# A change to a kernel

A Trainium2 kernel in raw Bass. Each change is traced through the code before it is run; then its result is given, and at the end why.

## The inputs

From the reference program:

~~~python
kernel_name = 'mk_macaron_d1_jaxref_r8_d07b52'
~~~

The reference program's inputs, by name, type and shape:

~~~text
L0_attn_x: float32 [4, 1024, 128]
L0_attn_w_qkv: float32 [128, 384]
L0_attn_w_proj: float32 [128, 128]
L0_ffn_router_w: float32 [128, 14]
L0_ffn_rms_w: float32 [14, 128]
L0_ffn_w1: float32 [14, 128, 256]
L0_ffn_w2: float32 [14, 256, 128]
L0_ffn_rms_w_s: float32 [2, 128]
L0_ffn_w1_s: float32 [2, 128, 256]
L0_ffn_w2_s: float32 [2, 256, 128]
~~~

## The kernel

This version passes the check below. Parts that the changes do not touch are left out, as marked.

~~~python
import math
from contextlib import ExitStack
import concourse.bass as bass
import numpy as np
from concourse import mybir
from concourse.alu_op_type import AluOpType as ALU
F32 = mybir.dt.float32
BF16 = mybir.dt.bfloat16
U32 = mybir.dt.uint32
I32 = mybir.dt.int32
ACT = mybir.ActivationFunctionType
AXX = mybir.AxisListType.X
P = 128
BATCH, SEQ, D = 4, 1024, 128
HEADS, DH = 16, 8
HID = 256
E_ROUTED, E_SHARED = 14, 2
EXPERTS = E_ROUTED + E_SHARED
LN_EPS, RMS_EPS, GATE_EPS = 1e-5, 1.1920929e-07, 1e-9
TILES = BATCH * SEQ // P
BT = SEQ // P
CT = 4
CHUNK = CT * P
# ... lines 24 to 30 stand in the diff
GC = CHUNKS // GROUPS
TOP_K = 2
RTILES = (TOP_K * GT * P + E_ROUTED * (P - 1)) // P
PAIRS = (RTILES + 1) // 2
RTILES = 2 * PAIRS
RS = 16
UNROLL = 4
LOOPS = (5, 2)
ROUTED = GROUPS * PAIRS
BLOCK = 4
BLOCKS = GT // BLOCK
MOVES = TOP_K * GT
MOVE_SEMS = 2
SCATTERS, GATHERS = (0, 1, 4, 5), (2, 3, 6, 7)
GH = 4
UNITS = HEADS // GH
PARTS = 3
TERMS = PARTS * PARTS * DH
PASS1_ROWS = TERMS + PARTS
PASS2_ROWS = PASS1_ROWS + PARTS
HALF = 512
VW = DH + 1
# ... lines 53 to 57 left out
def first_pass_banks():
    banks = []
    for it in range(BT):
        if it >= 4:
            banks += [([(h, it, 0, HALF)], 0) for h in range(GH)]
        width = P * (it % 4 + 1)
        each = {1: 4, 2: 2, 3: 1, 4: 1}[it % 4 + 1]
        for h0 in range(0, GH, each):
# ... lines 66 to 72 left out
assert sum(BANKS_IN) == NB
# ... lines 74 to 81 left out
BODY_STEPS = ([(0, 0, s) for s in range(TURN, NS)] + [(0, g, s) for g in range(1, UNITS) for s in range(NS)]
# ... lines 83 to 99 left out
NEXT_BATCHS = ("xn0", "xn1", "q0", "q1", "k0", "k1", "v0", "v1")
START = [(0, 0, 0, n) for n in (*NEXT_BATCHS, "max")]
USES = [(db, g, s, n) for db, g, s in BODY_STEPS for n in uses_at(g, s)]
USES_LAST = [(db, g, s, n) for db, g, s in LAST_STEPS for n in uses_at(g, s)
             if n not in NEXT_BATCHS and (g, s, n) != (UNITS - 1, 8, "max")]
END = [(1, 0, 1, "o1"), (1, 0, 2, "att0"), (1, 0, 3, "att1"), (1, 0, 4, "proj0"), (1, 0, 5, "proj1")]
def numbered(uses, g, s, db=0):
    return [(i, n) for i, (d, ug, us, n) in enumerate(uses) if (d, ug, us) == (db, g, s)]
SHARED_FIRST = NH
# ... lines 109 to 125 stand in the diff
STATS_AT = [7, 8, 9, 10]
NORM_TILES = BT // len(STATS_AT)
NORMED_IN = [3, 3, 2]
def build(nc, x, x_rows, w_qkv, w_proj, router_w, rms_w, w1, w2, rms_w_s, w1_s, w2_s, alibi, out):
    ctx = ExitStack()
    with ctx:
        def sb(name, shape, dt=F32):
            return ctx.enter_context(nc.sbuf_tensor(name, shape, dt))
        def sem(name):
            return ctx.enter_context(nc.semaphore(name))
        xs = sb("xs", [P, TILES, D])
        w12 = sb("w12", [P, EXPERTS, 2 * HID])
        w1s = w12[:, :, 0:HID]
        w2s = w12[:, :, HID:2 * HID].rearrange("p e (c d) -> p e c d", d=D)
        wr = sb("wr", [P, E_ROUTED])
        rms_rows = sb("rms_rows", [EXPERTS, D])
        rms_cols = sb("rms_cols", [P, EXPERTS])
        wqkv = sb("wqkv", [P, 3 * D])
        wproj = sb("wproj", [P, D])
# ... lines 145 to 158 left out
        xT2 = [sb(f"xT{i}", [P, CHUNK]) for i in range(2)]
        work = sb("work", [P, 2 * RING, CHUNK])
        th = [work[:, i, :] for i in range(RING)]
        uu = [work[:, RING + i, :] for i in range(RING)]
        mx8 = sb("mx8", [P, GT, 8])
        ix8 = sb("ix8", [P, GT, 8], U32)
        ixf = sb("ixf", [P, GT, TOP_K])
        chosen = sb("chosen", [P, E_ROUTED, GT], BF16)
        posf = sb("posf", [P, TOP_K, GT])
        pos = [sb(f"pos{i}", [P, TOP_K, GT], U32) for i in range(GROUPS)]
# ... lines 169 to 174 left out
        gates = [sb(f"gates{i}", [P, TOP_K, GT]) for i in range(GROUPS)]
        xld = [sb(f"xld{i}", [P, 2, D]) for i in range(2)]
        xTp = [sb(f"xTp{i}", [P, 2 * P]) for i in range(2)]
        ysb = [sb(f"ysb{i}", [P, 2, D]) for i in range(2)]
# ... lines 179 to 188 left out
        def table(*dims, rows=P):
            at = taken[0]
            taken[0] += int(np.prod(dims))
            assert taken[0] <= 4 * SEQ
            flat = region_a[0:rows, :, :].rearrange("p a n -> p (a n)")[:, at:taken[0]]
# ... lines 194 to 199 left out
        hot = table(TOP_K, GT, E_ROUTED)
        seen = table(E_ROUTED, GT)
        rank = table(E_ROUTED, GT)
        picked = table(TOP_K, GT, E_ROUTED)
        more_than = table(E_ROUTED, GT)
        ended = table(RTILES, E_ROUTED, rows=1)
        xn = region_a[:, 0, :].rearrange("p (t d) -> p t d", d=D)
# ... lines 207 to 209 left out
        att = region_b[:, 0, :].rearrange("p (t d) -> p t d", d=D)
        attT = region_b[:, 1, :]
        rest = region_b[:, 2, :]
        vst = region_b[:, 3, :].rearrange("p (t d) -> p t d", d=D)
        xh = region_b.rearrange("p a (t d) -> p (a t) d", d=D)
        def xh_tile(t):
            return xh[:, (t + GT) % TILES, :]
        got = [region.rearrange("p a (k t d) -> p (a k t) d", d=D, k=2).rearrange(
            "p (k t) d -> p k t d", k=TOP_K) for region in (region_a, region_c)]
        def got_rows(f, r, k, t):
            if f == 0 and r == 0:
                return xh[:, GT * (1 - t // BT) + BT * k + t % BT, :]
            return got[r][:, k, t, :]
        more_xT = region_a.rearrange("p a n -> p (a n)")[:, taken[0]:taken[0] + 2 * CHUNK]
        assert taken[0] + 2 * CHUNK <= 4 * SEQ
        w12c = [region_c[:, i, :].rearrange("p (a f) -> p a f", a=2) for i in range(UNROLL)]
        qp = sb("qp", [P, PARTS, SEQ], BF16)
        kp_f = sb("kp", [P, PARTS * SEQ // 2])
        kp = kp_f[:, :].bitcast(BF16).rearrange("p (c n) -> p c n", n=SEQ)
        vaug = sb("vaug", [P, BT, HEADS, VW])
        oT = [sb(f"oT{i}", [P, HALF]) for i in range(2)]
        xT = [xT2[0][:, :], xT2[1][:, :], more_xT[:, 0:CHUNK], more_xT[:, CHUNK:2 * CHUNK],
              kp_f[:, 0:CHUNK], kp_f[:, CHUNK:2 * CHUNK], oT[0][:, :], oT[1][:, :]]
        late_rows = region_c[:, :, :].rearrange("p a n -> p (a n)").bitcast(BF16).rearrange(
            "p (a h n) -> p a h n", a=2, h=GH)[0:PASS2_ROWS]
        qs = [sb(f"qs{g}", [PASS2_ROWS, GH, SEQ], BF16) for g in range(UNITS - 1)] + [late_rows[:, 0]]
        ks = [sb(f"ks{g}", [PASS2_ROWS, GH, SEQ], BF16) for g in range(UNITS - 1)] + [late_rows[:, 1]]
        ONES_ROWS = 16 * 2 * (UNITS - 1)
        pT = [[work[:, 4 * i + 2 * j:4 * i + 2 * j + 2, :] for j in range(2)] for i in range(2)]
        nmax = [sb(f"nmax{i}", [P, GH, BT]) for i in range(2)]
        nmax1 = sb("nmax_late_keys", [P, GH, 4])
        mrest = sb("mrest", [GH * BT, P])
        mp = sb("mp", [GH * BT, PARTS, P], BF16)
        rden = sb("rden", [P, 4, GH])
        al = kp_f[:, 0:SEQ]
        al_rest = vaug[:, :, :, :].rearrange("p t h c -> p (t h c)")[:, 0:SEQ]
        ap = qp
        sorted_x = [nc.dram_tensor(f"sorted_x{i}", [RTILES * P, D], F32, kind="Internal").ap()
                    for i in range(GROUPS)]
        sorted_y = [nc.dram_tensor(f"sorted_y{i}", [RTILES * P, D], F32, kind="Internal").ap()
                    for i in range(GROUPS)]
        q_scr = nc.dram_tensor("q_scr", [5, DH, HEADS, SEQ], BF16, kind="Internal").ap()
        k_scr = nc.dram_tensor("k_scr", [PARTS, DH, HEADS, SEQ], BF16, kind="Internal").ap()
        a_scr = nc.dram_tensor("a_scr", [PARTS, HEADS, SEQ], BF16, kind="Internal").ap()
        m_scr = nc.dram_tensor("m_scr", [2, PARTS, GH, BT, P], BF16, kind="Internal").ap()
        banks = ctx.enter_context(nc.psum_tensor("banks", [P, 8, 512], F32))
        ps_h = [banks[:, i, :] for i in range(RING)]
        ps_y = [banks[:, 4 + i, :] for i in range(2)]
# ... lines 258 to 263 left out
        ps_o = banks[:, 6, :]
# ... lines 265 to 277 left out
        ffn = []
        for f in range(2):
# ... lines 280 to 293 left out
            o.acc = sem(f"f{f}_shared_added")
# ... lines 295 to 304 left out
            ffn.append(o)
# ... lines 306 to 319 left out
        s_pw = sem("a_parts_written")
        s_rows = [sem(f"a_rows_loaded{g}") for g in range(UNITS)]
# ... lines 322 to 332 left out
        s_oz = sem("a_output_bank_zeroed")
# ... lines 334 to 336 left out
        def _(sp):
            def load_batch(b):
                sp.dma_start(xs[:, b * BT:(b + 1) * BT, :], x[:, b * BT:(b + 1) * BT, :]).then_inc(s_x[b], 16)
            sp.dma_start(al[0:HEADS, :], alibi).then_inc(s_al, 16)
            for b in range(GT // BT):
                load_batch(b)
            for dst, src in ((wr[:, :], router_w),
# ... lines 344 to 347 left out
                sp.dma_start(dst, src).then_inc(s_wsh, 16)
            for b in range(GT // BT, BATCH):
                load_batch(b)
            def fill(i):
                for at in range(0, RTILES, TILES):
                    n = min(TILES, RTILES - at)
                    sp.dma_start(sorted_x[i][at * P:(at + n) * P, :], x_rows[0:n * P, :]).then_inc(s_fill[i], 16)
            fill(0)
            for dst, src in ((w1s[:, 0:E_ROUTED, :], w1.rearrange("e d f -> d e f")),
                             *[(w2s[:, 0:E_ROUTED, c, :], w2[:, c * P:(c + 1) * P, :].rearrange(
                                 "e p d -> p e d")) for c in range(2)]):
                sp.dma_start(dst, src).then_inc(s_wrt, 16)
            fill(1)
            for dst, src in ((wqkv[:, :], w_qkv), (wproj[:, :], w_proj)):
                sp.dma_start(dst, src).then_inc(s_wat, 16)
            def constant_rows():
                sp.wait_ge(s_c, 1)
                for g in range(UNITS - 1):
                    for rows in (qs[g][TERMS:PASS1_ROWS], ks[g][PASS1_ROWS:PASS2_ROWS]):
                        sp.dma_start(rows.rearrange("p h (c n) -> p (h c) n", n=P),
                                     onesb[0:PARTS, :].unsqueeze(1).to_broadcast([PARTS, GH * BT, P])
                                     ).then_inc(s_ones, 16)
            def write_bias():
                sp.wait_ge(s_alp, 1)
                sp.dma_start(a_scr.rearrange("c h n -> h c n"), ap[0:HEADS, :, :]).then_inc(s_alw, 16)
                sp.wait_ge(s_alw, 16)
                for g in range(UNITS - 1):
                    bias_rows(g)
# ... lines 376 to 395 stand in the diff
                sp.dma_start(m_scr[g % 2].rearrange("c h t p -> (h t) c p"), mp[:, :, :]).then_inc(s_mw, 16)
                sp.wait_ge(s_mw, 16 * u + 16)
                sp.dma_start(qs[g][PASS1_ROWS:PASS2_ROWS, :, :],
                             m_scr[g % 2].rearrange("c h t p -> c h (t p)")).then_inc(s_mrow, 16)
            def rows_of(b, g, before):
                sp.wait_ge(s_pv, 2 + (before * UNITS + g + 1) * NS)
                load_rows(g)
            def pairs(f):
                o = ffn[f]
                def load(r, i, k):
                    q0 = r * PAIRS + k
                    if k >= 2 or r:
                        sp.wait_ge(o.pt, UNROLL * i + q0 - 1)
                    rows = sorted_x[r].rearrange("(j t p) d -> j p t d", p=P, t=2)
                    sp.dma_start(xld[q0 % 2][:, :, :], rows[bass.ds(UNROLL * i + k, 1)].rearrange(
                        "j p t d -> (j p) t d")).then_inc(o.xl[q0 % 2], 16)
                for r in range(GROUPS):
                    for s, count in moved(MOVES * SCATTERS[GROUPS * f + r], MOVES):
                        sp.wait_ge(s, count)
                    load(r, 0, 0)
                    load(r, 0, 1)
                    with sp.Fori(0, LOOPS[r]) as i:
                        for k in range(UNROLL):
                            load(r, i, k + 2)
                    for k in range(UNROLL * LOOPS[r] + 2, PAIRS):
                        load(r, 0, k)
# ... lines 422 to 429 stand in the diff
            sp.wait_ge(s_ones, ONES_ROWS)
            for rows in (qs[UNITS - 1][TERMS:PASS1_ROWS], ks[UNITS - 1][PASS1_ROWS:PASS2_ROWS]):
                sp.dma_start(rows, ks[0][PASS1_ROWS:PASS2_ROWS, :, :]).then_inc(s_alr, 16)
            bias_rows(UNITS - 1)
            load_rows(UNITS - 1)
            with sp.Fori(0, BATCH - 1) as b:
                max_rows(b, 1)
                max_rows(b, 2)
                write_parts(b + 1)
# ... lines 439 to 444 left out
            for g in range(1, UNITS):
                max_rows(BATCH - 1, g)
            pairs(1)
            for t in range(0, TILES, BLOCK):
                sp.wait_ge(ffn[1].add, t // BLOCK + 1)
                sp.dma_start(out[:, t:t + BLOCK, :], xs[:, t:t + BLOCK, :]).then_inc(s_out, 16)
            sp.wait_ge(s_out, 16 * (TILES // BLOCK))
        @block.gpsimd
        def _(pool):
# ... lines 454 to 482 left out
            def powers(t0, n, rms):
                v = slice(t0, t0 + n)
                w = slice(0, n)
# ... lines 486 to 503 left out
            def ffn_norms(f):
                o = ffn[f]
                for b in range(BATCH):
# ... lines 507 to 513 left out
                    for c in range(b * BT // CT, (b + 1) * BT // CT):
                        for t in range(c * CT, (c + 1) * CT):
# ... lines 516 to 518 left out
            def scatter(f, r):
                o = ffn[f]
                pool.wait_ge(o.pos, r + 1)
                pool.wait_ge(s_fill[r], 16 * -(-RTILES // TILES))
                for t in range(GT):
                    for k in range(TOP_K):
                        n = MOVES * SCATTERS[GROUPS * f + r] + TOP_K * t + k
# ... lines 526 to 530 left out
            def gather(f, r, first=0, end=MOVES):
                o = ffn[f]
# ... lines 533 to 535 left out
                for t in range(GT):
                    for k in range(TOP_K):
                        if not first <= TOP_K * t + k < end:
                            continue
                        n = MOVES * GATHERS[GROUPS * f + r] + TOP_K * t + k
# ... lines 541 to 545 left out
            def split(src, parts, tmp, n):
                nc.gpsimd.tensor_tensor(parts[:n, 0, :], src[:n, :], one[:n, :].to_broadcast([n, SEQ]), ALU.mult)
                pool.drain()
                nc.gpsimd.tensor_tensor(tmp[:n, :], src[:n, :], parts[:n, 0, :], ALU.subtract)
# ... lines 550 to 553 left out
            def values(b):
                v = vst[:, :, :].rearrange("p t (h d) -> p t h d", d=DH)
                for jt in range(BT):
                    if not isinstance(b, int):
                        pool.wait_ge(s_pv, 2 + b * UNITS * NS - (BT - 1 - jt))
                    nc.gpsimd.tensor_tensor(vaug[:, jt, :, 0:DH], v[:, jt, :, :],
                                            one[:, :].unsqueeze(2).to_broadcast([P, HEADS, DH]),
# ... lines 561 to 565 left out
            def make_parts(b, base, names):
                at = {n: i for i, (_, _, _, n) in enumerate(names)}
                pool.wait_ge(s_free, base + at["q1"] + 2)
                pool.wait_ge(s_pw, 128 * b)
# ... lines 570 to 578 left out
            nc.gpsimd.memset(vaug[:, :, :, DH:VW], 1.0)
# ... lines 580 to 586 left out
            with pool.Fori(0, BATCH - 1) as b:
                norm(b + 1)
                make_parts(b + 1, len(START) + b * len(USES), USES)
                pool.wait_ge(s_free, 2 + len(START) + b * len(USES) + [u[3] for u in USES].index("v1"))
# ... lines 591 to 597 left out
        def _(act):
            def transposed(f, i):
                o = ffn[f]
                act.wait_ge(o.xt, i + 1)
                nc.scalar.activation(xT[i], ps_t[i % 2], ACT.Copy).then_inc(o.xts, 1)
            def exps(f, r):
                act.wait_ge(ffn[f].lgs, r + 1)
                nc.scalar.activation(ex[:, :, :], below[:, :, :], ACT.Exp).then_inc(ffn[f].ex, 1)
            def run_ffn(f, prologue=False):
                o = ffn[f]
                shared = SHARED_OF[f]
                late, late_units = shared + ROUTED, NH * CHUNKS - shared
                def tanh(n):
                    act.wait_ge(o.h, n + 1)
                    nc.scalar.activation(th[n % RING], ps_h[n % RING], ACT.Tanh, scale=0.5).then_inc(o.t, 1)
# ... lines 613 to 615 left out
                for c in range(GC, CHUNKS):
                    transposed(f, c)
                for n in range(SHARED_FIRST, shared):
# ... lines 619 to 621 left out
                def bring(r, i, k):
                    q0 = r * PAIRS + k
                    act.wait_ge(o.pt, UNROLL * i + q0 + 1)
                    act.wait_ge(o.h, shared + UNROLL * i + q0 - 1)
                    nc.scalar.activation(xTp[q0 % 2][:, :], ps_tp[q0 % 2][:, 0:2 * P],
                                         ACT.Copy).then_inc(o.pe, 1)
                def pair_tanh(r, i, k):
                    q0 = r * PAIRS + k
                    act.wait_ge(o.h, shared + UNROLL * i + q0 + 1)
                    nc.scalar.activation(th[q0 % 2], ps_h[q0 % 2], ACT.Tanh, scale=0.5).then_inc(o.t, 1)
                def out_rows(r, i, k):
                    q0 = r * PAIRS + k
                    act.wait_ge(o.used, RING + shared + UNROLL * i + q0 + 1)
                    act.wait_ge(o.ys[q0 % 2], 16 * (UNROLL // 2 * i + q0 // 2 + 1))
                    nc.scalar.activation(ysb[q0 % 2].rearrange("p t d -> p (t d)"),
                                         ps_y[q0 % 2][:, 0:2 * D], ACT.Copy).then_inc(o.ye, 1)
                def store(r, i, k):
                    q0 = r * PAIRS + k
                    act.wait_ge(o.ye, 2 + UNROLL * i + q0 + 1)
                    rows = sorted_y[r].rearrange("(j t p) d -> j p t d", p=P, t=2)
                    act.dma_start(rows[bass.ds(UNROLL * i + k, 1)].rearrange("j p t d -> (j p) t d"),
                                  ysb[q0 % 2][:, :, :]).then_inc(o.ys[q0 % 2], 16)
                for r in range(GROUPS):
# ... lines 645 to 654 left out
                    for k in range(UNROLL * LOOPS[r], PAIRS):
# ... lines 656 to 661 left out
                        if prologue and r == GROUPS - 1 and k in PROLOGUE_PAIRS:
                            use(None, 0, PROLOGUE_PAIRS.index(k), START[PROLOGUE_PAIRS.index(k)][3])
                for m in range(late_units):
                    tanh(late + m)
# ... lines 666 to 668 left out
            def use(b, base, i, name):
# ... lines 670 to 672 left out
                cols = slice(j * 512, (j + 1) * 512)
# ... lines 674 to 680 left out
                elif name[:-1] == "q":
                    ins = nc.scalar.activation(qf[:, cols], ps_m, ACT.Copy, scale=DH ** -0.5)
# ... lines 683 to 690 left out
            def output(u, ih):
                act.wait_ge(s_pv, 2 + u * NS + LAST_OF_HALF[ih] + 1)
                nc.scalar.activation(oT[ih][:, :], ps_o, ACT.Copy).then_inc(s_ot, 1)
            def steps(b0, span, uses):
                base = len(START) + b0 * len(USES)
                before = []
                for db, g, s in span:
                    b = b0 + db
                    u = b * UNITS + g
# ... lines 700 to 720 left out
            run_ffn(0, True)
# ... lines 722 to 725 left out
            output(BATCH * UNITS - 1, 1)
# ... lines 727 to 730 left out
            run_ffn(1)
        @block.vector
        def _(dve):
            for f in range(2):
                dve.drain().then_inc(ffn[f].u, RING)
                dve.drain().then_inc(ffn[f].used, RING)
                dve.drain().then_inc(ffn[f].ye, 2)
                for i in range(2):
                    dve.drain().then_inc(ffn[f].ys[i], 16)
# ... lines 740 to 753 left out
            def batch_stats(f, b):
                statistics(b * BT, BT, b * BT)
                dve.drain().then_inc(ffn[f].mv, 1)
            def chunk_normed(f, c):
                b = c * CT // BT
                dve.wait_ge(ffn[f].rr, b + 1 if b < POOLS_BATCH else b)
                for t in range(c * CT, (c + 1) * CT):
                    nc.vector.tensor_scalar(xh_tile(t), xs[:, t, :], mv[:, t, 0:1], rr[:, t:t + 1],
                                            ALU.subtract, ALU.mult)
                dve.drain().then_inc(ffn[f].xh, 1)
            def add_part(f, r, i):
                j, k = i // TOP_K, i % TOP_K
                for s, count in moved(MOVES * GATHERS[GROUPS * f + r] + TOP_K * BLOCK * j, TOP_K * BLOCK):
                    dve.wait_ge(s, count)
                dve.drain()
                for t in range(BLOCK * j, BLOCK * (j + 1)):
                    rows = xs[:, r * GT + t, :]
                    nc.vector.scalar_tensor_tensor(rows, got_rows(f, r, k, t), gates[r][:, k, t:t + 1],
                                                   rows, ALU.mult, ALU.add)
                if k == TOP_K - 1:
                    dve.drain().then_inc(ffn[f].add, 1)
            def run_ffn(f, prologue=False):
                o = ffn[f]
                shared = SHARED_OF[f]
                late, late_units = shared + ROUTED, NH * CHUNKS - shared
                def by_tile(a):
                    return a.rearrange("p e t -> p t e")
                def choose(r, part):
# ... lines 782 to 806 left out
                    if part == 4:
                        dve.drain()
                        nc.vector.tensor_copy(ixf[:, :, :], ix8[:, :, 0:TOP_K])
                        dve.drain()
                        for j in range(TOP_K):
# ... lines 812 to 820 left out
                def place(r, part):
# ... lines 822 to 844 left out
                    if part == 2:
# ... lines 846 to 852 left out
                        for j in range(TOP_K):
# ... lines 854 to 873 left out
                        nc.vector.reciprocal(gates[r][:, 0, :], esum[:, :])
                        dve.drain()
                        nc.vector.tensor_tensor(gates[r][:, 1, :], gates[r][:, 0, :], ex[:, :, E_ROUTED],
                                                ALU.mult)
                def activations(n, slot):
                    dve.wait_ge(o.t, n + 1)
                    nc.vector.scalar_tensor_tensor(uu[slot], th[slot], 1.0, ps_h[slot],
                                                   ALU.add, ALU.mult).then_inc(o.u, 1)
                def add_shared(c, n):
# ... lines 883 to 889 stand in the diff
                    activations(n, n % RING)
                choose(0, 0)
                for n in range(SHARED_FIRST):
                    choose(0, n + 1)
                    shared_activations(n)
                for part in range(5):
                    place(0, part)
                add_shared(0, SHARED_FIRST)
                for c in range(POOLS_CHUNKS.stop, CHUNKS):
                    chunk_normed(f, c)
                for n in range(SHARED_FIRST, shared):
                    if n in CHOOSE_AT:
                        choose(1, CHOOSE_AT.index(n))
                    if n in PLACE_AT:
                        place(1, PLACE_AT.index(n))
                    if f == 0 and n == SCALE_FROM:
                        dve.wait_ge(s_wrt, 48)
                    shared_activations(n)
                    if f == 0 and n >= SCALE_FROM:
                        scale_weights(range(2 * (n - SCALE_FROM), min(2 * (n - SCALE_FROM + 1), E_ROUTED)))
                    if n % NH == 1 and n // NH > 1:
                        add_shared(n // NH - 1, (n // NH) * NH)
                add_shared(shared // NH - 1, shared)
                def pair_weights(r, i, k):
# ... lines 914 to 917 left out
                    dve.wait_ge(o.used, RING + shared + UNROLL * i + q0 - UNROLL + 1)
                    for a in range(2):
                        last = nc.vector.tensor_copy(w12c[q0 % UNROLL][:, a:a + 1, :],
                                                     w12[:, bass.ds(es[a], 1), :])
                    last.then_inc(o.w1, 1)
                def pair_activations(r, i, k):
                    q0 = r * PAIRS + k
                    dve.wait_ge(o.used, RING + shared + UNROLL * i + q0 - 1)
                    activations(shared + UNROLL * i + q0, q0 % 2)
                for r in range(GROUPS):
# ... lines 928 to 933 left out
                    for k in range(UNROLL * LOOPS[r], PAIRS):
                        pair_activations(r, 0, k)
                        if k + UNROLL - 1 < PAIRS:
                            pair_weights(r, 0, k + UNROLL - 1)
                        if r == GROUPS - 1:
                            for i in range(len(ADD_AT[f])):
                                if ADD_AT[f][i] == k:
                                    add_part(f, 0, i)
                        if prologue and r == GROUPS - 1 and k in STATS_PAIRS:
                            at = STATS_PAIRS.index(k) * BT // len(STATS_PAIRS)
                            statistics(at, BT // len(STATS_PAIRS), at)
                            if k == STATS_PAIRS[-1]:
# ... lines 946 to 965 stand in the diff
            def normed(b, first=0, n=BT):
                if first == 0:
                    dve.wait_ge(s_rr, b + 1)
                for t in range(first, first + n):
                    nc.vector.tensor_scalar(xn[:, t, :], xs[:, bass.ds(b * BT + t, 1), :],
                                            mv[:, t, 0:1], rstd[:, t:t + 1], ALU.subtract, ALU.mult)
                if first + n == BT:
                    dve.drain().then_inc(s_xn, 1)
            def reduce_bank(u, parity, n):
                pieces, half = BANKS[n]
                h0, it, _, w = pieces[0]
                dst = (nmax1[:, h0:h0 + len(pieces), it - 4] if half
                       else nmax[parity][:, h0:h0 + len(pieces), it])
                dve.wait_ge(s_b1, u * NB + n + 1)
                nc.vector.tensor_reduce(
                    dst, ps_1[n % 2][:, 0:len(pieces) * w].rearrange("p (h j) -> p h j", j=w),
# ... lines 982 to 987 left out
            def use(b, base, i, g, name, u_next):
# ... lines 989 to 991 left out
                if name == "max":
                    if u_next is not None:
                        dve.wait_ge(s_mw, 16 * u_next)
                    m = ps_m[0:GH * BT, 0:P]
# ... lines 996 to 1003 left out
                elif name[0] == "o":
                    ih = int(name[1])
                    gg = g if ih == 0 else (g - 1) % UNITS
                    v = ps_m.rearrange("p (t h c) -> p t h c", t=4, h=GH)
                    nc.vector.reciprocal(rden[:, :, :], v[:, :, :, DH])
                    dve.drain()
                    nc.vector.tensor_tensor(
                        att[:, 4 * ih:4 * ih + 4, gg * GH * DH:(gg + 1) * GH * DH
                            ].rearrange("p t (h d) -> p t h d", d=DH),
                        v[:, :, :, 0:DH], rden[:, :, :].unsqueeze(3).to_broadcast([P, 4, GH, DH]),
                        ALU.mult).then_inc(s_free, 1)
                else:
                    rows = xs[:, bass.ds(b * BT + 4 * int(name[-1]), 4), :]
                    nc.vector.tensor_tensor(rows, ps_m.rearrange("p (t d) -> p t d", t=4), rows,
                                            ALU.add).then_inc(s_free, 1)
            def first_parts(kind, part):
                src, parts = (qf, qp) if kind == "q" else (kf, kp)
                if part == 0:
                    if kind == "q":
                        dve.wait_ge(s_alw, 16)
                    dve.wait_ge(s_free, [u[3] for u in START].index(kind + "1") + 2)
                    nc.vector.tensor_copy(parts[:, 0, :], src[:, :])
                if part == 1:
                    nc.vector.tensor_tensor(rest[:, :], src[:, :], parts[:, 0, :], ALU.subtract)
# ... lines 1028 to 1034 left out
            def steps(b0, span, uses, last=False):
                base = len(START) + b0 * len(USES)
                before = []
                for db, g, s in span:
                    b = b0 + db
                    u = b * UNITS + g
                    banks_now, ahead = banks_at(s)
                    if last and g + ahead >= UNITS:
# ... lines 1043 to 1049 left out
                    if g == 0 and s in STATS_AT and not last:
                        at = STATS_AT.index(s) * NORM_TILES
# ... lines 1052 to 1054 left out
                    if g == 1 and s < len(NORMED_IN) and not last:
                        normed(b + 1, sum(NORMED_IN[:s]), NORMED_IN[s])
                    for i in range(TOP_K * BLOCKS):
                        if not uses and s == STEPS_ADD_AT[i]:
                            add_part(0, 1, i)
                    if last and g == 1 and s == 0:
                        batch_stats(1, 0)
                        batch_stats(1, 1)
                    if last and g == 2 and s < GC:
# ... lines 1064 to 1067 left out
                    if last and g == 3 and s == 0:
# ... lines 1069 to 1085 left out
            bias_parts()
            dve.wait_ge(s_rmsT, 1)
            dve.wait_ge(s_wsh, 16 * 6)
            nc.vector.tensor_copy(rms_cols[:, :], ps_t[0][:, 0:EXPERTS])
            dve.drain()
            scale_weights(range(E_ROUTED, EXPERTS))
            dve.drain().then_inc(s_wready, 1)
            for c in range(GC):
                chunk_normed(0, c)
            for b in range(GT // BT, BATCH):
# ... lines 1096 to 1109 stand in the diff
            steps(BATCH - 1, LAST_STEPS, USES_LAST, True)
            for i, (_, _, _, name) in enumerate(END):
                use(BATCH - 1, len(START) + (BATCH - 1) * len(USES) + len(USES_LAST), i, 0, name, None)
            dve.drain()
            batch_stats(1, BATCH - 1)
            run_ffn(1)
        @block.tensor
        def _(pe):
            mm = nc.tensor.matmul
            pe.wait_ge(s_id, 1)
# ... lines 1120 to 1123 left out
            def transposes(f, c):
                o = ffn[f]
# ... lines 1126 to 1131 left out
                for t in range(CT):
                    last = nc.tensor.transpose(ps_t[c % 2][:, t * P:(t + 1) * P],
                                               xh_tile(c * CT + t), ident[:, :])
                last.then_inc(o.xt, 1)
            def logits(f, c):
                pe.wait_ge(ffn[f].xts, c + 1)
                if c == GC:
                    pe.wait_ge(ffn[f].lgs, 1)
                for t in range(CT):
                    at = (c * CT + t) * RS
                    last = mm(ps_l[:, at:at + E_ROUTED], xT[c][:, t * P:(t + 1) * P],
                              wr[:, :], start=True, stop=True)
                last.then_inc(ffn[f].lg, 1)
# ... lines 1145 to 1150 left out
            def run_ffn(f, prologue=False):
                o = ffn[f]
                shared = SHARED_OF[f]
                late, late_units = shared + ROUTED, NH * CHUNKS - shared
                def hidden(n, x_from):
                    pe.wait_ge(o.u, n + 1)
                    e, half = HALVES[(n if n < shared else n - late) % NH]
                    mm(ps_h[n % RING], w1s[:, e, half * P:(half + 1) * P], x_from,
                       start=True, stop=True).then_inc(o.h, 1)
                def product(n):
                    m = n if n < shared else n - late + shared
# ... lines 1162 to 1172 stand in the diff
                    last.then_inc(o.used, 1)
                def ranks(r):
                    pe.wait_ge(o.cho, r + 1)
                    if r:
                        pe.wait_ge(o.pos, r)
                    c = chosen[:, :, :].rearrange("p e t -> p (e t)")
                    w = E_ROUTED * GT
                    mm(ps_r[:, 0:w], tri[:, :], c, start=True, stop=True)
                    mm(ps_r[:, 256:256 + w], onesb[:, :], c, start=True, stop=True).then_inc(o.cnt, 1)
# ... lines 1182 to 1184 left out
                for n in range(2):
                    hidden(n, xT[n // NH])
                for n in range(SHARED_FIRST):
                    if n + 2 < SHARED_FIRST:
                        hidden(n + 2, xT[(n + 2) // NH])
                    product(n)
                for c in range(GC, CHUNKS):
                    if c == RANKS_CHUNK[f]:
                        ranks(0)
                    if c == GC + 1:
                        pe.wait_ge(o.acc, 1)
# ... lines 1196 to 1198 left out
                logits(f, CHUNKS - 1)
                for n in range(SHARED_FIRST, SHARED_FIRST + 2):
                    hidden(n, xT[n // NH])
                for n in range(SHARED_FIRST, shared):
                    if n + 2 < shared:
                        hidden(n + 2, xT[(n + 2) // NH])
                    product(n)
                    if n == RANKS_AT:
                        ranks(1)
                def pair_transposes(r, i, k):
# ... lines 1209 to 1212 left out
                    for t in range(2):
                        last = nc.tensor.transpose(ps_tp[q0 % 2][:, t * P:(t + 1) * P], xld[q0 % 2][:, t, :],
                                                   ident[:, :])
                    last.then_inc(o.pt, 1)
                def pair_hidden(r, i, k):
# ... lines 1218 to 1220 left out
                    pe.wait_ge(o.u, RING + shared + UNROLL * i + q0 - 1)
                    for half in range(2):
                        for a in range(2):
                            at = (2 * half + a) * P
                            last = mm(ps_h[q0 % 2][:, at:at + P],
                                      w12c[q0 % UNROLL][:, a, half * P:(half + 1) * P],
                                      xTp[q0 % 2][:, a * P:(a + 1) * P], start=True, stop=True)
                    last.then_inc(o.h, 1)
                def pair_products(r, i, k):
                    q0 = r * PAIRS + k
                    pe.wait_ge(o.ye, UNROLL * i + q0 + 1)
                    pe.wait_ge(o.u, RING + shared + UNROLL * i + q0 + 1)
                    for a in range(2):
                        for half in range(2):
                            at = (2 * half + a) * P
                            last = mm(ps_y[q0 % 2][:, a * D:(a + 1) * D], uu[q0 % 2][:, at:at + P],
                                      w12c[q0 % UNROLL][:, a, HID + half * D:HID + (half + 1) * D],
                                      start=(half == 0), stop=(half == 1))
                    last.then_inc(o.used, 1)
# ... lines 1240 to 1242 left out
                pe.wait_ge(o.u, RING + shared)
                pe.wait_ge(o.acc, shared // NH)
                for r in range(GROUPS):
# ... lines 1246 to 1252 left out
                            pair_products(r, i, k)
                    for k in range(UNROLL * LOOPS[r], PAIRS):
                        if k + 2 < PAIRS:
                            pair_transposes(r, 0, k + 2)
                        if k + 1 < PAIRS:
                            pair_hidden(r, 0, k + 1)
                        elif r == GROUPS - 1:
                            hidden(late, xT[shared // NH])
                            hidden(late + 1, xT[shared // NH])
# ... lines 1262 to 1274 stand in the diff
                    pe.wait_ge(s_rows[g], 16 * 2 * PARTS * (b + 1))
                    if g == UNITS - 1:
                        pe.wait_ge(s_alr, 16 * (UNITS + 2))
                pe.wait_ge(s_red, u * NB + n + 1)
                for j, (h, it, j0, w) in enumerate(pieces):
                    dst = ps_1[n % 2][:, j * w:(j + 1) * w]
                    diagonal = j0 + w == (it + 1) * P
                    last = mm(dst, qs[g][0:PASS1_ROWS, h, it * P:(it + 1) * P],
                              ks[g][0:PASS1_ROWS, h, j0:j0 + w], start=True, stop=not diagonal)
                    if diagonal:
                        last = mm(dst[:, w - P:w], identb[:, :], maskb[:, :], start=False, stop=True)
                last.then_inc(s_b1, 1)
            def scores(u, g, s, pair):
                jt, i0, w, ih = STEPS[s]
                pe.wait_ge(s_e, u * 2 * NS + 2 * s + pair + 1)
                for j in range(2):
                    h = 2 * pair + j
                    diagonal = i0 == jt * P
                    last = mm(ps_s[pair][:, j, 0:w], ks[g][:, h, jt * P:(jt + 1) * P],
                              qs[g][:, h, i0:i0 + w], start=True, stop=not diagonal)
                    if diagonal:
                        last = mm(ps_s[pair][:, j, 0:P], maskb[:, :], identb[:, :], start=False, stop=True)
                last.then_inc(s_s, 1)
            def weigh(u, b, g, s):
# ... lines 1299 to 1304 left out
                for h in range(GH):
                    last = mm(ps_o[32 * h:32 * h + VW, i0 - HALF * ih:HALF],
                              vaug[:, jt, g * GH + h, :], pT[s % 2][h // 2][:, h % 2, 0:w],
                              start=(jt == 0), stop=(s == LAST_OF_HALF[ih]))
                last.then_inc(s_pv, 1)
            def use(b, base, i, name, u, g):
                kind, j = (name, 0) if name == "max" else (name[:-1], int(name[-1]))
                cols = slice(512 * j, 512 * (j + 1))
# ... lines 1313 to 1319 left out
                if kind in ("xn", "att"):
                    src = xn if kind == "xn" else att
                    for t in range(4):
                        last = nc.tensor.transpose(ps_m[:, t * P:(t + 1) * P], src[:, 4 * j + t, :],
                                                   ident[:, :])
                elif kind in ("q", "k"):
                    at = 0 if kind == "q" else D
                    last = mm(ps_m, wqkv[:, at:at + D], xnT[:, cols], start=True, stop=True)
                elif kind in ("v", "proj"):
                    src, w = (xnT, wqkv[:, 2 * D:]) if kind == "v" else (attT, wproj[:, :])
                    for t in range(4):
                        last = mm(ps_m[:, t * D:(t + 1) * D], src[:, (4 * j + t) * P:(4 * j + t + 1) * P], w,
                                  start=True, stop=True)
                elif kind == "max":
                    last = nc.tensor.transpose(ps_m[0:GH * BT, 0:P],
                                               nmax[g % 2][:, :, :].rearrange("p h t -> p (h t)"), ident[:, :])
                else:
                    for t in range(4):
                        last = nc.tensor.transpose(ps_m[:, t * P:(t + 1) * P], oT[j][:, t * P:(t + 1) * P],
                                                   ident[:, :])
                last.then_inc(s_use, 1)
            def steps(b0, span, uses, last=False):
                base = len(START) + b0 * len(USES)
                for db, g, s in span:
                    b = b0 + db
                    u = b * UNITS + g
                    s1, g1 = (s + 1, g) if s + 1 < NS else (0, (g + 1) % UNITS)
                    u1 = u if s + 1 < NS else u + 1
                    more = not (last and g == UNITS - 1 and s == NS - 1)
                    todo, ahead = banks_at(s)
                    if last and g + ahead >= UNITS:
                        todo = []
                    gb, bb = (g + ahead) % UNITS, b + (g + ahead) // UNITS
# ... lines 1353 to 1363 left out
                        first_pass(u + ahead, bb, gb, n)
                    for i, name in numbered(uses, g, s, db):
                        if name == "max":
                            use(0, base, i, name, u + 1, g + 1)
                        elif name in ("o0", "o1"):
                            use(0, base, i, name, u if name == "o0" else u - 1, 0)
                        else:
                            use(b + 1, base, i, name, 0, 0)
                    weigh(u, b, g, s)
# ... lines 1373 to 1391 stand in the diff
            with pe.Fori(0, BATCH - 1) as b:
                steps(b, BODY_STEPS, USES)
            steps(BATCH - 1, LAST_STEPS, USES_LAST, True)
            for i, (_, _, _, name) in enumerate(END):
                use(0, len(START) + (BATCH - 1) * len(USES) + len(USES_LAST), i, name,
                    BATCH * UNITS - 1, 0)
                if i == 0:
                    pe.wait_ge(s_red, 2 + BATCH * UNITS * NB)
                    pe.wait_ge(s_e, 2 + 2 * BATCH * UNITS * NS)
# ... lines 1401 to 1404 left out
            run_ffn(1)
def kernel(L0_attn_x, L0_attn_w_qkv, L0_attn_w_proj, L0_ffn_router_w, L0_ffn_rms_w, L0_ffn_w1,
# ... lines 1407 to 1422 left out
    out = nc.dram_tensor("out", (BATCH, SEQ, D), F32, kind="ExternalOutput").ap()
# ... lines 1424 to 1428 left out
~~~

## The check

Each version is built for the chip and then run in the instruction-level simulator with its race detector on. The run must end, and the outputs must be finite and agree with the reference within bounds. A version can fail by a data race, a semaphore race, a deadlock, NaN or inf, wrong values, a read of memory that it has not written, or a refusal by the build. The simulator fills memory that was never written with NaN and refuses most reads of bytes that still belong to an earlier tile.

## Change 1, to the kernel above

~~~diff
--- before.py
+++ after.py
@@ -24,7 +24,7 @@
 CHUNKS = TILES // CT
 HALVES = [(e, half) for e in range(E_ROUTED, EXPERTS) for half in range(2)]
 NH = len(HALVES)
-SHARED_OF = (NH * CHUNKS * 3 // 4, NH * CHUNKS // 2)
+SHARED_OF = (NH * CHUNKS // 2, NH * CHUNKS // 2)
 RING = 4
 GROUPS = 2
 GT = TILES // GROUPS
@@ -109,17 +109,22 @@
 CHOOSE_AT = [5, 6, 7, 8, 9]
 PLACE_AT = [11, 12, 13, 14, 15]
 EXPS_AT = 7
-SCALE_FROM = 16
+SCALE_FROM = 9
 RANKS_CHUNK = [4, 4]
 RANKS_AT = 9
-ADD_AT = ([9, 10, 13, 14], [8, 9, 12, 13, 15, 16, 18, 19])
+ADD_AT = ([9, 10, 14, 15], [9, 10, 15, 16, 21, 22])
 GATHER_FIRST = 22
-STATS_PAIRS = [15, 16]
+STATS_PAIRS = [16, 17]
 NORMED_AT = 18
 PROLOGUE_PAIRS = [19, 20, 21, 22]
 STEPS_ADD_AT = [0, 0, 1, 1, 2, 3, 4, 5]
 PROLOGUE_LATE = len(NEXT_BATCHS) - len(PROLOGUE_PAIRS)
-LATE_ADD_AT = [8, 9, 12, 13, 15]
+LATE_ADD_FIRST = [3, 4]
+LATE_ADD_AT = [8, 9, 15]
+HOLE_UNITS = 11
+UNIT_BANKS = [6, 12, 18, 24, 30]
+UNITS_AHEAD = 2
+assert HOLE_UNITS + len(UNIT_BANKS) == NH * CHUNKS - SHARED_OF[0]
 Q_PARTS_FROM, K_PARTS_FROM = 0, 3
 POOLS_BATCH = 2
 POOLS_CHUNKS = range(POOLS_BATCH * BT // CT, (POOLS_BATCH + 1) * BT // CT)
@@ -376,20 +381,28 @@
             def bias_rows(g):
                 sp.dma_start(ks[g][TERMS:PASS1_ROWS, :, :],
                              a_scr[:, g * GH:(g + 1) * GH, :]).then_inc(s_alr, 16)
-            def write_parts(b):
+            def write_queries(b):
                 sp.wait_ge(s_parts, 2 * b + 1)
                 for c in range(5):
                     sp.dma_start(q_scr[c].rearrange("d h n -> h d n"), qp[:, c % PARTS, :]).then_inc(s_pw, 16)
+            def write_keys(b):
                 sp.wait_ge(s_parts, 2 * b + 2)
                 for c in range(PARTS):
                     sp.dma_start(k_scr[c].rearrange("d h n -> h d n"), kp[:, c, :]).then_inc(s_pw, 16)
                 sp.wait_ge(s_pw, 128 * b + 128)
-            def load_rows(g):
+            def write_parts(b):
+                write_queries(b)
+                write_keys(b)
+            def load_block(g, a, dst, src):
+                rows = slice(a * PARTS * DH, (a + 1) * PARTS * DH)
+                sp.dma_start(dst[rows, :, :], src[:, :, g * GH:(g + 1) * GH, :].rearrange(
+                    "c d h n -> (c d) h n")).then_inc(s_rows[g], 16)
+            def load_rows(g, queries=True, keys=True):
                 for a in range(PARTS):
-                    rows = slice(a * PARTS * DH, (a + 1) * PARTS * DH)
-                    for dst, src in ((qs[g], q_scr[a:a + PARTS]), (ks[g], k_scr)):
-                        sp.dma_start(dst[rows, :, :], src[:, :, g * GH:(g + 1) * GH, :].rearrange(
-                            "c d h n -> (c d) h n")).then_inc(s_rows[g], 16)
+                    if queries:
+                        load_block(g, a, qs[g], q_scr[a:a + PARTS])
+                    if keys:
+                        load_block(g, a, ks[g], k_scr)
             def max_rows(b, g):
                 u = b * UNITS + g
                 sp.wait_ge(s_mp, u + 1)
@@ -422,8 +435,12 @@
             constant_rows()
             write_bias()
             pairs(0)
-            write_parts(0)
-            for g in range(UNITS - 1):
+            write_queries(0)
+            sp.wait_ge(s_pw, 16 * 5)
+            load_rows(0, keys=False)
+            write_keys(0)
+            load_rows(0, queries=False)
+            for g in range(1, UNITS - 1):
                 load_rows(g)
             max_rows(0, 0)
             sp.wait_ge(ffn[0].add, GROUPS * BLOCKS)
@@ -883,7 +900,8 @@
                     dve.drain()
                     dve.wait_ge(o.used, RING + n)
                     rows = xs[:, c * CT:(c + 1) * CT, :]
-                    nc.vector.scalar_tensor_tensor(rows, ps_y[0].rearrange("p (t d) -> p t d", t=CT), 0.25,
+                    summed = ps_o if f == 0 and n > late else ps_y[0]
+                    nc.vector.scalar_tensor_tensor(rows, summed.rearrange("p (t d) -> p t d", t=CT), 0.25,
                                                    rows, ALU.mult, ALU.add).then_inc(o.acc, 1)
                 def shared_activations(n):
                     dve.wait_ge(o.used, n + 1)
@@ -946,20 +964,29 @@
                                 dve.drain().then_inc(s_mv, 1)
                         if prologue and r == GROUPS - 1 and k == NORMED_AT:
                             normed(0)
-                for m in range(late_units):
+                def late_unit(m):
                     shared_activations(late + m)
                     if m % NH == 1 and m >= NH:
                         add_shared((shared + m) // NH - 1, late + m // NH * NH)
+                def finish():
+                    add_shared(CHUNKS - 1, late + late_units)
+                def add_rest():
+                    for i in range(len(ADD_AT[f]), TOP_K * BLOCKS):
+                        add_part(f, 0, i)
+                for m in range(late_units if f else HOLE_UNITS):
+                    late_unit(m)
                     if prologue:
                         for kind, first in (("q", Q_PARTS_FROM), ("k", K_PARTS_FROM)):
                             if first <= m < first + 4:
                                 first_parts(kind, m - first)
+                    if f and m in LATE_ADD_FIRST:
+                        add_part(f, 0, len(ADD_AT[f]) + LATE_ADD_FIRST.index(m))
                     for i in range(len(LATE_ADD_AT)):
                         if f and m == LATE_ADD_AT[i]:
                             add_part(f, 1, i)
-                add_shared(CHUNKS - 1, late + late_units)
-                for i in range(len(ADD_AT[f]), TOP_K * BLOCKS):
-                    add_part(f, 0, i)
+                if f == 0:
+                    return late_unit, finish, add_rest
+                finish()
                 if f:
                     for i in range(len(LATE_ADD_AT), TOP_K * BLOCKS):
                         add_part(f, 1, i)
@@ -1096,14 +1123,20 @@
                 dve.wait_ge(s_x[b], 16)
                 batch_stats(0, b)
             dve.wait_ge(s_c, 1)
-            run_ffn(0, True)
-            nc.vector.memset(ps_o, 0.0).then_inc(s_oz, 1)
+            late_unit, finish, add_rest = run_ffn(0, True)
             for n in range(NB):
                 reduce_bank(0, 0, n)
+                if n + UNITS_AHEAD in UNIT_BANKS:
+                    late_unit(HOLE_UNITS + UNIT_BANKS.index(n + UNITS_AHEAD))
+                if n == UNIT_BANKS[-1] + 1:
+                    finish()
+                    dve.drain()
+                    nc.vector.memset(ps_o, 0.0).then_inc(s_oz, 1)
             join_maxima(0)
             use(0, 0, len(START) - 1, 0, "max", None)
             for n in range(EARLY):
                 reduce_bank(1, 1, n)
+            add_rest()
             steps(0, FIRST_STEPS, [])
             with dve.Fori(0, BATCH - 1) as b:
                 steps(b, BODY_STEPS, USES)
@@ -1162,11 +1195,12 @@
                     c, (e, half) = m // NH, HALVES[m % NH]
                     if m % NH == 0 and c:
                         pe.wait_ge(o.acc, c)
-                    if n == late:
+                    if f and n == late:
                         pe.wait_ge(o.ye, 2 + ROUTED - 1)
                     pe.wait_ge(o.u, RING + n + 1)
+                    into = ps_o if f == 0 and n >= late else ps_y[0]
                     for t in range(CT):
-                        last = mm(ps_y[0][:, t * D:(t + 1) * D],
+                        last = mm(into[:, t * D:(t + 1) * D],
                                   uu[n % RING][:, t * P:(t + 1) * P], w2s[:, e, half, :],
                                   start=(m % NH == 0 and t == 0), stop=(m % NH == NH - 1),
                                   skip_group_check=True)
@@ -1262,13 +1296,16 @@
                         pair_products(r, 0, k)
                         if prologue and r == GROUPS - 1 and k in PROLOGUE_PAIRS:
                             use(0, 0, PROLOGUE_PAIRS.index(k), START[PROLOGUE_PAIRS.index(k)][3], 0, 0)
-                for m in range(late_units):
+                def late_unit(m):
+                    if m + 2 < late_units:
+                        hidden(late + m + 2, xT[(shared + m + 2) // NH])
+                    product(late + m)
+                for m in range(late_units if f else HOLE_UNITS):
                     if prologue and m < PROLOGUE_LATE:
                         i = len(PROLOGUE_PAIRS) + m
                         use(0, 0, i, START[i][3], 0, 0)
-                    if m + 2 < late_units:
-                        hidden(late + m + 2, xT[(shared + m + 2) // NH])
-                    product(late + m)
+                    late_unit(m)
+                return late_unit
             def first_pass(u, b, g, n):
                 pieces, half = BANKS[n]
                 if n == 0:
@@ -1373,19 +1410,20 @@
                     for n in todo[3:]:
                         first_pass(u + ahead, bb, gb, n)
             head(0)
-            run_ffn(0, True)
-            pe.wait_ge(s_oz, 1)
+            late_unit = run_ffn(0, True)
             pe.wait_ge(s_alr, 16 * (UNITS - 1))
             pe.wait_ge(s_ones, ONES_ROWS)
-            pe.wait_ge(ffn[0].acc, CHUNKS)
-            pe.wait_ge(ffn[0].u, RING + NH * CHUNKS + ROUTED)
             pe.wait_ge(ffn[0].ye, 2 + ROUTED)
             for n in range(NB):
                 first_pass(0, 0, 0, n)
+                if n in UNIT_BANKS:
+                    late_unit(HOLE_UNITS + UNIT_BANKS.index(n))
             use(0, 0, len(START) - 1, "max", 0, 0)
             for n in range(EARLY):
                 first_pass(1, 0, 1, n)
             pe.wait_ge(s_mrow, 16)
+            pe.wait_ge(s_oz, 1)
+            pe.wait_ge(ffn[0].u, RING + NH * CHUNKS + ROUTED)
             scores(0, 0, 0, 0)
             scores(0, 0, 0, 1)
             steps(0, FIRST_STEPS, [])
~~~

### Trace

1. Hunks in order.
 - `SHARED_OF[0]` falls from 24 to 16. With NH = 4 and CHUNKS = 8, f = 0 defers 16 shared units instead of 8.
 - `SCALE_FROM` 16→9, shorter `ADD_AT`, later `STATS_PAIRS`, new `LATE_ADD_FIRST`, `HOLE_UNITS` = 11 and `UNIT_BANKS`. `K_PARTS_FROM` stays 3.
 - SP: `write_parts` and `load_rows` are split (q_scr, k_scr, s_pw, s_rows, s_parts).
 - DVE `add_shared`: reads `ps_o` for f = 0 late chunks.
 - DVE `run_ffn`: 11 late units inside; the rest, `finish` and `add_rest` are returned.
 - DVE main: late units among `reduce_bank`, memset of `ps_o` after `finish`, then `add_rest`.
 - PE `product`: f = 0 late output goes to `ps_o` (bank 6).
 - PE late loop: 11 units, the rest among first-pass banks. The waits on s_oz and o.u move before `scores`; the waits on o.acc ≥ CHUNKS and on ye change place or go.

2. Constants. RTILES is (4096 + 1778)//128 = 45, so PAIRS = 23 and ROUTED = 46. For f = 0, shared = 16, late = 62, late_units = 16. The assertion `HOLE_UNITS + len(UNIT_BANKS) == NH * CHUNKS - SHARED_OF[0]` gives 11 + 5 = 16. `SCALE_FROM` = 9: units 9 to 15 scale experts 0 to 13, two per unit, which is 14 experts, so all routed weights are scaled by unit 15. NB is 38 (two halves of 4+2+4/1... counted next), to be checked.

3. NB corrected: widths 1 to 4 group 4, 2, 1, 1 heads, giving 1+2+4+4 = 11 banks per four tiles, 22 for eight, plus 4 × 4 = 16 extra for it ≥ 4, total 38. `UNIT_BANKS` ends at 30, and finish runs at n = 31 < 38. Both exist.

4. SP split. `write_queries(0)` issues 5 DMAs on s_pw, and `sp.wait_ge(s_pw, 16 * 5)` is the full count of exactly those five, with no key write issued yet. `load_rows(0, keys=False)` then reads q_scr after it has landed. `write_keys(0)` waits `128 * b + 128`, which is 8 × 16. The s_rows[0] total is still 6 × 16 = `16 * 2 * PARTS`. This closes.

5. Which xT does a late hidden read now? `hidden(late + m + 2, xT[(shared + m + 2) // NH])` with shared = 16: units 0 to 3 read xT[4], 4 to 7 xT[5], 8 to 11 xT[6], 12 to 15 xT[7]. The list says xT[4] is `kp_f[:, 0:CHUNK]` and xT[5] is `kp_f[:, CHUNK:2 * CHUNK]`. With shared = 24 the late units read only xT[6] and xT[7], the oT buffers. So kp_f has a longer life now.

6. Who writes kp_f in that time? `kp = kp_f.bitcast(BF16)` as "p (c n)" with n = 1024: part 0 covers floats 0 to 511 (xT[4]), part 1 floats 512 to 1023 (xT[5]), part 2 floats 1024 to 1535. DVE runs `first_parts("k", m - 3)` for m = 3, 4, 5, 6. At m = 3, `nc.vector.tensor_copy(parts[:, 0, :], src[:, :])` overwrites xT[4]. Before it, `activations` for unit late+3 waits `o.t, n + 1`, which follows tanh late+3, which waits `o.h, n + 1`, so hidden(late+3), the last reader of xT[4], is complete. This part is safe.

7. Part 1 of kp, over xT[5]: the last reader is hidden(late+7), and another is hidden(late+6). The middle lines of `first_parts` are left out, but the loop guard `first <= m < first + 4` puts all key parts at m ≤ 6, and all three parts are stored by SP's `write_keys` from kp. Their natural order (part 0 copy, rest, part 1 copy, part 2) puts part 1 at m = 5, and m = 6 is the latest possible.
 - At m = 6 DVE has waited o.t ≥ late+7, so hidden(late+6) is complete. `shared_activations` waits `o.used, n + 1` = late+7, and o.used starts at RING = 4, so products through late+2 are complete.
 - `add_shared` at m = 5 waits `RING + n` with n = late + 4, so products through late+3 are complete.
 - PE order is hidden 5, product 3, hidden 6, product 4, hidden 7, product 5. Hidden 7 stands after product 4, which nothing above requires.
 - Hidden(late+7) itself waits `o.u, n + 1` = late+8, i.e. activation late+3 only. That orders it after DVE m = 3, not against m = 5 or 6.

8. Could the s_free wait order it? Key part 0 waits for START index 5 + 2 = 7, the evacuation of k1. PE issues k1 as i = 4 + 1 at m = 1, before hidden(late+3). This gives nothing about hidden 6 or 7. The first activation that needs hidden 7 is DVE m = 7, after all four key parts. So a DVE write into floats 512 to 1023 of kp_f and the PE moving-operand read of the same bytes have no order. If DVE gets there first, the hidden product reads bf16 key parts as fp32.

9. Could a wait in the left-out lines of `first_parts` close it? DVE would have to wait on something that follows hidden(late+7), such as o.h, o.t or o.used, inside code that this change leaves untouched; the old schedule had no late reader of kp_f. No printed line closes it.

10. `ps_o` as late target: chunk 4 to 7 products start with `start` at m % 4 == 0 after `pe.wait_ge(o.acc, c)`, so each sum is evacuated before it is restarted. `n > late` in add_shared: chunk 3 is called before the routed pairs with n = shared = 16, reading ps_y[0]; chunk 4 has n = 66, reading ps_o. finish has n = 78. The memset follows finish and a drain, and PE's `weigh` comes after `s_oz`. Closed. Other aliases of bank 6 are in left-out lines.

11. Interleaving. PE unit 11 at bank 6 needs activation late+11, which DVE issues at n = 4 (4 + 2 = 6) after reducing bank 4. PE reaches it without needing a later DVE step, and hidden(late+11) was issued at unit 9. Last: PE unit 15 at bank 30, DVE activation at n = 28; finish at n = 31 needs product 15, done on PE before bank 31. No cycle. xT[7] = oT[1] is last read at unit 13's issue of hidden 15, before the attention outputs.

12. add_rest handles tiles 8 to 15 before `steps(0, FIRST_STEPS, [])`; batch 0 rows are added at pairs 9, 10, 14 and 15, before statistics at 16. f = 1 has 6 + 2 = 8 first-group parts. Closed.

13. Weighing. The fault in steps 5 to 8 comes from moving chunks 4 and 5 past the key split while `K_PARTS_FROM` stayed at 3. It is a missing order on every schedule, reported at the overlapping access before any output comparison. Wrong values are its second form. The forecast is a data race on kp_f between DVE's key part 1 and PE's hidden(late+6) and hidden(late+7).

Verdict before the run: it fails with a data race (chance of passing: 7 in 100).

### Result

The version failed with a data race.

~~~text
RaceCondition: Single-core race (core 0)
WRITE(kp) without proper synchronization with prior op READ(kp) which is PE instruction #652, but this WRITE is only synchronized with PE instructions through #651.
Prior Instruction I-8773 :  PE Matmult wait:S[f0_act_ready]>=69 out=[dt.float32@banks_set:[[4096, 128], [1, 512]]] in=[dt.float32@kp_set+512:[[1536, 128], [1, 512]], dt.float32@w12_set+7680:[[8192, 128], [1, 128]]] start_tensor_calc=True stop_tensor_calc=True tile_size=(128, 128) tile_position=(0, 0)  update:S[f0_hidden]++1
Current Instruction I-5147 : DVE TensorCopy out=[dt.bfloat16@kp_set+1024:[[3072, 128], [1, 1024]]] in=[dt.float32@region_b_set+2048:[[4096, 128], [1, 1024]]] 
~~~

## Trying a fix

Step 7 found it. The DVE write at bf16 kp_set+1024 is key part 1 (xT[5]); the PE read at float kp_set+512, waiting f0_act_ready>=69, is hidden(late+6), n = 68. `K_PARTS_FROM` must place the writes after activation late+7; 7 does so for every part.

~~~diff
--- before.py
+++ after.py
@@ -126,5 +126,5 @@
 UNITS_AHEAD = 2
 assert HOLE_UNITS + len(UNIT_BANKS) == NH * CHUNKS - SHARED_OF[0]
-Q_PARTS_FROM, K_PARTS_FROM = 0, 3
+Q_PARTS_FROM, K_PARTS_FROM = 0, 7
 POOLS_BATCH = 2
 POOLS_CHUNKS = range(POOLS_BATCH * BT // CT, (POOLS_BATCH + 1) * BT // CT)
~~~

Key parts now run at m = 7 to 10, inside `HOLE_UNITS` = 11. Activation late+7 waits for tanh late+7, hence for hidden(late+7), the last reader of xT[5], so both kp_f reads are ordered first. PE reaches the key rows only after its 11 units, so no cycle appears. The remaining risk is a second fault in left-out aliases of banks or regions, which the race stopped short of showing. Chance of passing: 84 in 100.

The patched version deadlocked.

~~~text
DeadlockException: Deadlock detected!
simulate(): machine quiescent with 11 timeline(s) still parked — deadlock:
  Core 0: DVE waits for PE, PE waits for DVE.
  The program has branches, so an instruction said to be still to come may never run.
  Core 0: DVE is stuck at I-5202 (TensorReduce, kernel.py:1007): a_first_pass_bank (Sem187) is 13 and must be >= 14. PE I-8890 (Matmult, kernel.py:1319) would add 1, but comes 5 instructions after I-8884, where PE is stuck; 290 more instructions would add to it.
  Core 0: PE is stuck at I-8884 (EventSemaphore, just before kernel.py:1203): f0_shared_added (Sem127) is 6 and must be >= 7. DVE I-5214 (TensorScalarPtr, kernel.py:904) would add 1, but comes 7 instructions after I-5202, where DVE is stuck; 1 more instruction would add to it.
[cut]
~~~

### A second try, on top of the first

The race no longer shows; the run now reaches a deadlock that it hid. PE has passed bank 12 and stands in `product(late + 12)`: m = 28, so c = 7 and it waits for f0_shared_added >= 7; it is 6. The seventh add is chunk 6, made by DVE's `late_unit(13)` (13 % NH == 1), which `UNIT_BANKS` = 18 and `UNITS_AHEAD` = 2 place after `reduce_bank` 16. DVE is stuck at bank 13 (a_first_pass_bank 13, needs 14), which PE issues only after product 12. Interleaving the units with the banks set this off. The add must come before `reduce_bank` 13. `late_unit(12)` runs after bank 10, and the add needs only product 11, issued after PE bank 6. Chunk 7 is added by `finish`, so no other add is misplaced.

~~~diff
--- before.py
+++ after.py
@@ -967,5 +967,5 @@
                 def late_unit(m):
                     shared_activations(late + m)
-                    if m % NH == 1 and m >= NH:
+                    if m % NH == (1 if f or m < HOLE_UNITS else 0) and m >= NH:
                         add_shared((shared + m) // NH - 1, late + m // NH * NH)
                 def finish():
~~~

For f = 0 the adds fall at m = 5, 9 and 12, then `finish`: still four, for chunks 4 to 7. At m = 12 the arguments are chunk 6 and n = late + 12, as before. Units 13 to 15 meet PE at banks 18, 24 and 30, with activations after banks 16, 22 and 28, and no product there waits for another add. f = 1 is unchanged. A later race over left-out aliases remains possible. Chance of passing: 82 in 100.

The patched version passed the check.

The run confirms that both the race and the deadlock are gone in the simulator; the patched version was not run on a chip. The patch cures both faults. `K_PARTS_FROM` = 7 orders more than the race asks, so the "must" of the first try is too strict for part 0: its write was already ordered at m = 3, and only part 1 has to wait for m = 7. By the #651 boundary the copy of part 1 ran at m = 5 with `K_PARTS_FROM` = 3, so 5 would put it at m = 7; the guard of that copy is in left-out lines, and 5 was not run. Chunk 6 is now added one unit earlier. Calling `add_shared` for chunk 6 between `reduce_bank` 10 and 13 would also serve. The first try's "no cycle appears" holds for the key parts it moved, but not for the version, which still had the cycle between the units and the banks. That fault stood in printed lines, not in the left-out aliases where the first try placed the remaining risk.

## Why change 1 failed

The deciding rule comes from the Trainium skill's page "Trainium Architecture — The Big Picture": engines run in parallel, and unsynchronised access to the same memory is a real hazard. Before the change, late units of f = 0 read only xT[6] and xT[7], outside `kp_f`, so the key parts had no late reader to wait for. With shared = 16 they also read xT[4] and xT[5], which lie in `kp_f`, and no wait orders hidden(late+6) before the copy of key part 1. A chip is therefore exposed. Whether DVE would actually overtake PE there was not run.

The second fault follows another rule: when two engines alternate over banks and also over units, each wait must be met by work that the other engine reaches without needing anything that the waiter issues only after that wait, here the waiter's next bank. Before the change, both engines finished all late units and chunk additions of f = 0 before the first bank, so no wait on `o.acc` stood between banks.

The trace in hindsight. The forecast was right. Steps 5 to 8 decided it, naming key part 1 against hidden(late+6), which the message confirms. Step 7 placed the copy at m = 5 from left-out lines; the #651 boundary fits that. The extra reader late+7 is not in the message.

Step 11's "No cycle" is false, as the deadlock after the first try showed. Its account of unit 11 at bank 6 holds, but it never checked unit 12, whose product begins a new chunk. Step 10 closed that same `o.acc` wait without asking when it is met. The patched version adds chunk 6 at unit 12, after bank 10, and passes.

To carry over. When work is deferred past an alias's next writer, recompute which buffer each deferred unit reads. When it is interleaved with another two-engine handshake, check every wait of each unit, accumulator restarts included, against the other engine's new position.
